# A change to a kernel

A Trainium2 kernel in raw Bass. Each change is traced through the code before it is run; then its result is given, and at the end why.

## The inputs

The reference program's inputs, by name, type and shape:

~~~text
L0_attn_x: float32 [8, 512, 128]
L0_attn_fw_Win: float32 [128, 512]
L0_attn_fw_convw: float32 [256, 4]
L0_attn_fw_convb: float32 [256]
L0_attn_fw_Wx: float32 [256, 40]
L0_attn_fw_Wdt: float32 [8, 256]
L0_attn_fw_bdt: float32 [256]
L0_attn_fw_Alog: float32 [256, 16]
L0_attn_fw_D: float32 [256]
L0_attn_fw_Wout: float32 [256, 128]
L0_attn_bw_Win: float32 [128, 512]
L0_attn_bw_convw: float32 [256, 4]
L0_attn_bw_convb: float32 [256]
L0_attn_bw_Wx: float32 [256, 40]
L0_attn_bw_Wdt: float32 [8, 256]
L0_attn_bw_bdt: float32 [256]
L0_attn_bw_Alog: float32 [256, 16]
L0_attn_bw_D: float32 [256]
L0_attn_bw_Wout: float32 [256, 128]
L0_attn_fwn_w: float32 [128]
L0_attn_fwn_b: float32 [128]
L0_attn_fin_w: float32 [128]
L0_attn_fin_b: float32 [128]
L0_attn_ff_W1: float32 [128, 256]
L0_attn_ff_b1: float32 [256]
L0_attn_ff_W2: float32 [256, 128]
L0_attn_ff_b2: float32 [128]
L0_ffn_w1_w: float32 [512, 128]
L0_ffn_w1_s: float32 [512]
L0_ffn_w2_w: float32 [512, 128]
L0_ffn_w2_s: float32 [512]
L0_ffn_h1_w: float32 [512, 512]
L0_ffn_h1_s: float32 [512]
L0_ffn_h2_w: float32 [512, 512]
L0_ffn_h2_s: float32 [512]
L0_ffn_w3_w: float32 [128, 512]
L0_ffn_w3_s: float32 [128]
L1_attn_wq: float32 [128, 1024]
L1_attn_wk_down: float32 [128, 64]
L1_attn_wv_down: float32 [128, 64]
L1_attn_wk_up: float32 [32, 128]
L1_attn_wv_up: float32 [32, 128]
L1_attn_wo: float32 [1024, 128]
L1_ffn_w_gate: float32 [128, 8]
L1_ffn_w1: float32 [8, 128, 256]
L1_ffn_w3: float32 [8, 128, 256]
L1_ffn_w2: float32 [8, 256, 128]
~~~

## The kernel

This version passes the check below. Parts that the changes do not touch are left out, as marked.

~~~python
from contextlib import ExitStack
import numpy as np
import concourse.bass as bass
from concourse import mybir
F32 = mybir.dt.float32
BF16 = mybir.dt.bfloat16
U32 = mybir.dt.uint32
ALU = mybir.AluOpType
ACT = mybir.ActivationFunctionType
AX = mybir.AxisListType
P = 128
T = 512
TT = T // P
D = 128
DI = 256
NH = DI // P
S = 16
R = 8
CU = P // S
NJ = 32 // CU
KC = 4
NU = NH * 16
HID = 512
NC = HID // P
HEADS, KV, LAT = 8, 2, 32
REP = HEADS // KV
E, EH = 8, 256
# ... lines 28 to 30 left out
C_ID, C_CEN, C_MEAN, C_RED, C_MASK, C_LT, C_SEL = 0, 128, 256, 384, 512, 640, 704
C_END = C_SEL + NJ * P
# ... lines 33 to 39 left out
        for part in range(3):
# ... lines 41 to 45 left out
PER = dict(
    x_in=16, stacked=16 * 48, stored=16,
    full_m=0, full=0, dt_full=64, du_full=64, y_red=16, att=8,
# ... lines 49 to 53 left out
    x3=1, lg=1, gmax=1, gexp=1, gates=1, ea=16, eh=16, eo=8, acc=8, mv=1, trs=1, outn=1,
    logv=7, dve_m=14, dve_r=11,
# ... lines 56 to 64 stand in the diff
def mamba_uses():
    uses = [("xT", "xT", 1)]
    for d in range(2):
# ... lines 68 to 75 stand in the diff
        return [(f"cen{n}", "norm", n + 1), (f"var{n}", "rstd", n + 1)]
    uses = [("mo0", "resid", 1), ("mo1", "resid", 2), ("cen0", "norm", 1), ("cen1", "norm", 2),
            ("var0", "rstd", 1), ("var1", "rstd", 2)]
    uses += [("ff0", "relu", 1), ("ff1", "relu", 2), ("ffo", "resid", 3)] + norm(2) + norm(3)
    for c in range(0, NC, 2):
        uses += [(f"a{c}", "a1", c + 1), (f"a{c + 1}", "a1", c + 2), (f"b{c}", "h0", c + 1), (f"b{c + 1}", "h0", c + 2)]
    uses += [(f"g1_{c}", "g1", c + 1) for c in range(NC)]
    uses += [(f"g2_{c}", "g2", c + 1) for c in range(NC)]
    uses += [("fo", "resid", 4)] + norm(4)
    for k in range(KV):
        uses += [(f"q{k}", "qT", k + 1), (f"k{k}", "kT", k + 1)]
    uses += [("v", "vlat", 1)]
    for j in range(HEADS * TT + 3):
        if j < HEADS * TT:
            uses += [(f"s{j}", "pexp", j + 1)]
        if j in (6, REP * TT + 6):
            uses += [(f"att{j // (REP * TT)}", "yT", j // (REP * TT) + 1)]
        if 2 <= j < HEADS * TT + 2:
            uses += [(f"t{j - 2}", "pt", j - 1)]
    uses += [("ao", "resid", 5)] + norm(5)
    uses += [("x3", "x3", 1), ("lg", "lg", 1)]
    for e in range(E + 1):
        if e < E:
            uses += [(f"ea{e}{c}", "ea", 2 * e + c + 1) for c in range(2)]
            uses += [(f"eb{e}{c}", "eh", 2 * e + c + 1) for c in range(2)]
        if e >= 1:
            uses += [(f"eo{e - 1}", "eo", e)]
    return uses
def place(uses, bank_of, before):
    placed, last, i = {}, dict(before), 0
    for name, semaphore, count in uses:
# ... lines 107 to 129 stand in the diff
    each = (sum(rest) + sum(mamba)) / SLOTS
    steps, done, k = [], 0.0, 0
    for n, m in enumerate(mamba):
        done += m
        steps.append(0)
        while k < len(rest) and (done + rest[k] / 2 <= each * (n + 1) or n == SLOTS - 1):
            done += rest[k]
            k += 1
# ... lines 138 to 145 stand in the diff
def alone(steps):
    for _ in steps:
        pass
def two_layer_kernel(nc, a, out):
    B = a["x"].shape[0]
    with ExitStack() as ctx:
        def sb(name, shape, dt=F32):
# ... lines 153 to 159 stand in the diff
        center = const[:, C_CEN:C_CEN + P]
        mean = const[:, C_MEAN:C_MEAN + P]
        sel = sb("sel", [P, NJ, P], BF16)
# ... lines 163 to 165 left out
        eps = sb("eps", [P, 1])
        one = sb("one", [P, 1])
        mhalf = sb("mhalf", [P, 1])
        tick = sb("tick", [P, 1])
# ... lines 170 to 175 left out
        A = [sb(f"A{d}", [P, NU]) for d in range(2)]
        wout = [sb(f"wout{d}", [P, NH, D]) for d in range(2)]
        nrm = sb("nrm", [P, 4])
        fb = sb("fb", [P, 3])
        fwb2 = sb("fwb2", [P, 1])
        ffw1 = sb("ffw1", [P, 2 * D])
        ffw2 = sb("ffw2", [P, 2, D])
        w1T = sb("w1T", [P, HID])
        w2T = sb("w2T", [P, HID])
        h1T = sb("h1T", [P, NC, HID])
        h2T = sb("h2T", [P, NC, HID])
        w3T = sb("w3T", [P, NC, D])
        sc = sb("sc", [P, 4, NC])
        s3 = sb("s3", [P, 1])
        wkd = sb("wkd", [P, KV, LAT])
        wkrep = sb("wkrep", [P, KV, REP, LAT])
        wvd = sb("wvd", [P, KV * LAT])
        wup = sb("wup", [LAT, 2, P])
        wupT = sb("wupT", [P, 2, LAT])
        wqk = sb("wqk", [P, HEADS, LAT])
        wvo = sb("wvo", [P, KV, D])
# ... lines 197 to 199 left out
        ew2 = sb("ew2", [P, E, 2, D])
        xtok = sb("xtok", [P, TT, D])
# ... lines 202 to 206 left out
        sz = [sb(f"sz{d}", [P, NH, T]) for d in range(2)]
        dtin = sb("dtin", [32 + R, T])
        brep = [sb(f"brep{d}", [P, T]) for d in range(2)]
        crep = [sb(f"crep{d}", [P, T]) for d in range(2)]
# ... lines 211 to 217 left out
        stk = sb("stk", [P, 2, 2, 4, T], BF16)
        dbu = sb("dbu", [P, 2, T])
        hst = sb("hst", [P, 3, T])
        hc = sb("hc", [P, 6, T])
        yg = tpos
        res = sb("res", [P, T])
        sq = sb("sq", [P, T])
        lnv = sb("lnv", [P, T])
        rstd = sb("rstd", [P, T])
        mix = sb("mix", [P, 4, T])
        nf, a1 = mix[:, 0:2, :], mix[:, 2:4, :]
        yy = sb("yy", [P, T])
        xn = sb("xn", [P, 2, T])
        qz = sb("qz", [P, REP, P])
        h0 = sb("h0", [P, NC, T])
        g1 = sb("g1", [P, NC, T])
# ... lines 234 to 239 left out
        x3 = yy[:].rearrange("p (n d) -> p n d", n=TT)
        gy = nf.rearrange("p e (n d) -> p e n d", n=TT)
# ... lines 242 to 254 stand in the diff
        zsum = sb("zsum", [P, HEADS * TT])
        rz = sb("rz", [P, HEADS * TT])
        lg = sb("lg", [P, TT, E])
# ... lines 258 to 268 left out
        lnv4 = sb("lnv4", [P, TT])
        rst4 = sb("rst4", [P, TT])
# ... lines 271 to 282 stand in the diff
            return 16 if name in ("x_in", "stacked", "stored") else 1
        def counts(b, ahead=0):
            def row(name, k):
                return b * PER[name] + (ahead * PER[name] + k + first(name))
            return row
        def out_rows(b):
            return out[bass.ds(b, 1)].rearrange("o (n p) d -> p (o n) d", p=P)
        def turned():
            yield from (("alog", d) for d in range(2))
            yield from (("w1", 0), ("w2", 0))
            yield from (("h1", c) for c in range(NC))
            yield from (("h2", c) for c in range(NC))
# ... lines 295 to 315 stand in the diff
                      (raw3, a["w3_w"]),
                      (wq, a["wq"]), (wup[:, 0, :], a["wk_up"]), (wup[:, 1, :], a["wv_up"]),
# ... lines 318 to 396 stand in the diff
                    for i, (l, r) in enumerate(zip(lhs, rhs)):
                        ins = pe.matmul(use(name)[rows, :], l, r, start=(i == 0), stop=(i == len(lhs) - 1))
                    ins.then_inc(sem["full_m"], 1)
# ... lines 400 to 404 left out
                def dt_product(hf):
                    d, h = divmod(hf, NH)
                    pe.wait_ge(sem["dtin"], row("dtin", d + 1))
                    rows = slice(32 * d, 32 * d + R)
                    product(f"dtp{hf}", [wdt[rows, h * P:(h + 1) * P]], [dtin[rows, :]])
                def spread(n):
                    d, m = divmod(n, NU)
# ... lines 412 to 432 stand in the diff
                        red = const[:, C_RED + 32 * j:C_RED + 32 * j + 32]
                        ins = pe.matmul(ps_y[32 * q:32 * q + 32, :], red, hc[:, (4 * k + q) % 6, :],
                                        start=(j == 0), stop=(j == 3))
                    ins.then_inc(sem["y_red"], 1)
                for slot in range(SLOTS):
                    if slot == 1:
                        pe.wait_ge(sem[M_USE["xT"][1][0]], row(*M_USE["xT"][1]))
                        pe.wait_ge(sem["x_in"], row("x_in", 16))
                        for n in range(TT):
                            ins = pe.transpose(use("xT")[:, n * P:(n + 1) * P], xtok[:, n, :], ident)
                        ins.then_inc(sem["full_m"], 1)
# ... lines 444 to 466 left out
            def rest(row):
# ... lines 468 to 471 left out
                    ins.then_inc(sem["full"], 1)
                def product(name, lhs, rhs):
                    o = claim(name)
                    for i, (l, r) in enumerate(zip(lhs, rhs)):
                        ins = pe.matmul(o[:], l, r, start=(i == 0), stop=(i == len(lhs) - 1))
                    done(ins)
                pe.wait_ge(sem["gated"], row("gated", 4))
# ... lines 479 to 481 left out
                for d in range(2):
                    pe.wait_ge(sem["resid"], row("resid", d + 1))
                    product(f"cen{d}", [center], [nf[:, d, :]])
# ... lines 485 to 492 stand in the diff
                    yield
                    pe.wait_ge(sem["sq"], row("sq", n + 1))
# ... lines 495 to 505 left out
                pe.wait_ge(sem["norm"], row("norm", 4))
# ... lines 507 to 511 left out
                for name, src, w in (("g1", "h0", h1T), ("g2", "g1", h2T)):
                    pe.wait_ge(sem[src], row(src, 4))
                    x_in = h0 if name == "g1" else g1
# ... lines 515 to 518 left out
                pe.wait_ge(sem["g2"], row("g2", 4))
# ... lines 520 to 522 left out
                pe.wait_ge(sem["norm"], row("norm", 5))
# ... lines 524 to 549 left out
                def values(g):
                    k, t = divmod(g, TT)
                    if t == 0:
                        claim(f"att{k}")
                        pe.wait_ge(sem["vlat"], row("vlat", 1))
                    pe.wait_ge(sem["pt"], row("pt", REP * (g + 1)))
                    for j in range(t + 1):
                        for r in range(REP):
                            ins = pe.matmul(ps_att[LAT * r:LAT * (r + 1), t * P:(t + 1) * P],
                                            vlat[:, j, k * LAT:(k + 1) * LAT], pt[:, r, j * P:(j + 1) * P],
                                            start=(j == 0), stop=(j == t))
                    ins.then_inc(sem["att"], 1)
# ... lines 562 to 573 left out
                pe.wait_ge(sem["norm"], row("norm", 6))
# ... lines 575 to 592 left out
                for e in range(E + 1):
# ... lines 594 to 598 left out
                    if e >= 1:
                        down(e - 1)
# ... lines 601 to 616 stand in the diff
                    return use(name)
                def dt_step(hf, k):
                    d, h = divmod(hf, NH)
                    if k == 0:
# ... lines 621 to 624 left out
                        act.activation(texp[:], tlog[:], ACT.Exp, scale=-1.0).then_inc(sem["expd"], 1)
# ... lines 626 to 628 left out
                        act.activation(tlog[:], texp[:], ACT.Ln, bias=one[:, 0:1]).then_inc(sem["logd"], 1)
                    elif k == 2:
                        act.wait_ge(sem["du"], row("du", hf + 1))
                        act.wait_ge(sem["stacked"], row("stacked", 16 * 12 * hf))
                        act.activation(parts[:, 0, :, :], dd[:], ACT.Copy).then_inc(sem["hi"], 1)
# ... lines 634 to 657 stand in the diff
                    for hf in range(2 * NH):
                        if slot in DT_SLOTS[hf]:
                            dt_step(hf, DT_SLOTS[hf].index(slot))
                    n = slot - PREP
                    if 0 <= n < UNITS:
                        d, m = divmod(n, NU)
                        half, j, q = m // 16, m % 16 // 4, m % 4
                        g = (4 * half + q) * NJ + j
                        act.wait_ge(sem["dt_full"], row("dt_full", n + 1))
# ... lines 667 to 672 left out
            def rest(row, out_row):
                def full(name):
                    act.wait_ge(sem["full"], row("full", R_USE[name][2] + 1))
                    return use(name)
                def square(n):
                    act.activation(sq[:], full(f"cen{n}")[:], ACT.Square).then_inc(sem["sq"], 1)
                def root(n):
                    act.activation(lnv[:], full(f"var{n}")[:], ACT.Ln, bias=eps[:, 0:1]).then_inc(sem["logv"], 1)
                    act.wait_ge(sem["norm"], row("norm", n))
                    act.wait_ge(sem["logv"], row("logv", n + 1))
# ... lines 683 to 694 stand in the diff
                                   ).then_inc(sem["relu"], 1)
# ... lines 696 to 728 left out
                for j in range(HEADS * TT + 3):
                    if j < HEADS * TT:
# ... lines 731 to 734 left out
                        act.activation(pexp[:, j % 2, 0:w], use(f"s{j}")[:, 0:w], ACT.Exp,
                                       bias=nmax[:, j:j + 1], accum_out=zsum[:, j:j + 1]
# ... lines 737 to 741 left out
                            act.wait_ge(sem["att"], row("att", k // REP))
# ... lines 743 to 753 left out
                for e in range(E + 1):
                    if e < E:
                        for i in (2 * e, 2 * e + 1):
                            if i >= 2:
                                act.wait_ge(sem["eh"], row("eh", i - 1))
                            act.activation(ea[:, i % 2, :], full(f"ea{e}{i % 2}")[:], ACT.Silu).then_inc(sem["ea"], 1)
# ... lines 760 to 764 left out
                act.activation(lnv4[:], mv[:, :, 1], ACT.Ln, bias=eps[:, 0:1]).then_inc(sem["logv"], 1)
                act.wait_ge(sem["logv"], row("logv", 7))
                act.activation(rst4[:], lnv4[:], ACT.Exp, scale=-0.5).then_inc(sem["trs"], 1)
                yield
# ... lines 769 to 786 stand in the diff
                for w in range(2):
                    cut = wx[d][:, :, R + S * w:R + S * (w + 1)]
# ... lines 789 to 811 stand in the diff
                    return use(name)
# ... lines 813 to 816 left out
                    dve.wait_ge(sem["dve_m"], row("dve_m", links[0]))
# ... lines 818 to 823 stand in the diff
                        dve.wait_ge(sem["expd"], row("expd", hf + 1))
                        dve.tensor_scalar(tsel[:], texp[:], SMALL, None, ALU.is_gt)
                    elif k == 1:
# ... lines 827 to 831 left out
                        dve.wait_ge(sem["lo"], row("lo", hf))
                        dve.tensor_tensor(dd[:, 0, :], tser[:], tpos[:], ALU.add).then_inc(sem["dt"], 1)
                        dve.wait_ge(sem["dt"], row("dt", hf + 1))
# ... lines 835 to 840 stand in the diff
                def scan(n):
                    dve.wait_ge(sem["dbu"], row("dbu", n + 1))
                    dve.wait_ge(sem["dA"], row("dA", n + 1))
                    dve.wait_ge(sem["hc"], row("hc", max(n - 2, 0)))
                    dve.tensor_tensor_scan(hst[:, n % 3, :], ps_dt[n % 2][:], dbu[:, n % 2, :], 0.0,
                                           ALU.mult, ALU.add).then_inc(sem["scan"], 1)
                def gate(hf):
                    d, h = divmod(hf, NH)
                    dve.wait_ge(sem["y_red"], row("y_red", 4 * hf + 4))
                    dve.scalar_tensor_tensor(yg[:], u[d][:, h, :], cols[d][:, 2, h:h + 1], ps_y[:],
                                             ALU.mult, ALU.add).then_inc(sem["yskip"], 1)
                    dve.wait_ge(sem["yskip"], row("yskip", hf + 1))
                    o = gT[d][:, h, :] if d == 0 else gT[d][:, h, ::-1]
                    dve.tensor_tensor(o, yg[:], sz[d][:, h, :], ALU.mult).then_inc(sem["gated"], 1)
                for slot in range(SLOTS):
# ... lines 856 to 858 left out
                    elif slot in (3, 5):
# ... lines 860 to 862 left out
                            dve.wait_ge(sem["full"], before("full", R_USE[f"mo{d}"][2] + 1))
# ... lines 864 to 874 left out
                        ins.then_inc(sem["conv"], 1)
                    elif slot in (6, 8):
                        d = slot // 2 - 3
                        dve.tensor_copy(dtin[32 * d:32 * d + R, :], full(f"dtin{d}")[32 * d:32 * d + R, :]
                                        ).then_inc(sem["dtin"], 1)
# ... lines 880 to 882 left out
                    n = slot - PREP
                    if 0 <= n < UNITS:
# ... lines 885 to 892 stand in the diff
                def full(name):
                    dve.wait_ge(sem["full"], row("full", R_USE[name][2] + 1))
                    return use(name)
                links = [0]
                def link(ins):
                    links[0] += 1
                    ins.then_inc(sem["dve_r"], 1)
# ... lines 900 to 913 stand in the diff
                dve.tensor_scalar(yy[:], nf[:, 0, :], nrm[:, 0:1], fwb2[:, 0:1], ALU.mult, ALU.add
# ... lines 915 to 923 left out
                dve.wait_ge(sem["norm"], row("norm", 3))
# ... lines 925 to 939 left out
                dve.wait_ge(sem["norm"], row("norm", 4))
# ... lines 941 to 955 left out
                        dve.wait_ge(sem["full"], row("full", R_USE[f"s{i - REP}"][2] + 1))
# ... lines 957 to 971 left out
                        dve.wait_ge(sem["att"], row("att", TT * (k + 1)))
                        dve.tensor_copy(yT[:, k, :], ps_att[:]).then_inc(sem["yT"], 1)
                    yield
                dve.wait_ge(sem["norm"], row("norm", 5))
# ... lines 976 to 1008 left out
                            dve.wait_ge(sem["full"], row("full", R_USE[f"eo{e - 2}"][2] + 1))
# ... lines 1010 to 1036 left out
                for n in range(TT):
                    ins = dve.tensor_scalar(otok[:, n, :], acc[:, n, :], mv[:, n, 0:1], rst4[:, n:n + 1],
                                            ALU.subtract, ALU.mult)
# ... lines 1040 to 1048 stand in the diff
            pool.memset(qz[:], 0.0)
            pool.memset(xpad[:, :, 0:KC - 1], 0.0).then_inc(w_set, 1)
            def mamba(row):
                def dt_step(hf, k):
                    if k == 0:
                        pool.wait_ge(sem["third"], row("third", hf + 1))
                        pool.tensor_tensor(tser[:], tser[:], texp[:], ALU.mult).then_inc(sem["series"], 1)
                    elif k == 2:
                        pool.wait_ge(sem["hi"], row("hi", hf + 1))
                        pool.tensor_tensor(dd[:], dd[:], parts[:, 0, :, :], ALU.subtract
                                           ).then_inc(sem["res"], 1)
                    elif k == 3:
                        pool.wait_ge(sem["mid"], row("mid", hf + 1))
                        pool.tensor_tensor(parts[:, 2, :, :], dd[:], parts[:, 1, :, :], ALU.subtract
                                           ).then_inc(sem["lo"], 1)
                for slot in range(SLOTS):
                    for hf in range(2 * NH):
                        if slot in DT_SLOTS[hf]:
                            dt_step(hf, DT_SLOTS[hf].index(slot))
                    n = slot - PREP - 1
                    if 0 <= n < UNITS:
                        pool.wait_ge(sem["scan"], row("scan", n + 1))
                        pool.wait_ge(sem["y_red"], row("y_red", max((n - 6) // 4 + 1, 0)))
                        pool.tensor_tensor(hc[:, n % 6, :], hst[:, n % 3, :], crep[n // NU][:], ALU.mult
# ... lines 1073 to 1079 stand in the diff
                        i = j - 1
                        w = (head(i)[1] + 1) * P
                        pool.wait_ge(sem["rz"], row("rz", i + 1))
                        if i >= 2:
                            pool.wait_ge(sem["full"], row("full", R_USE[f"t{i - 2}"][2] + 1))
                        pool.tensor_tensor(pn[:, i % 2, 0:w], pexp[:, i % 2, 0:w],
                                           rz[:, i:i + 1].broadcast_to([P, w]), ALU.mult).then_inc(sem["pn"], 1)
# ... lines 1087 to 1101 left out
                        yield
                yield
# ... lines 1104 to 1110 stand in the diff
    for pre in _PRE:
        if name.startswith(pre):
# ... lines 1113 to 1122 left out
    for name, value in list(inputs.items()) + [("const", constants())]:
# ... lines 1124 to 1132 left out
~~~

## The check

Each version is built for the chip and then run in the instruction-level simulator with its race detector on. The run must end, and the outputs must be finite and agree with the reference within bounds. A version can fail by a data race, a semaphore race, a deadlock, NaN or inf, wrong values, a read of memory that it has not written, or a refusal by the build. The simulator fills memory that was never written with NaN and refuses most reads of bytes that still belong to an earlier tile.

## Change 1, to the kernel above

~~~diff
--- before.py
+++ after.py
@@ -56,9 +56,10 @@
 )
 PREP, UNITS = 12, 2 * NU
 SLOTS = PREP + UNITS + 3
-DTP_SLOT = (7, 8, PREP + 10, PREP + 26)
-DT_SLOTS = ((7, 8, 9, 10), (PREP + 1, PREP + 2, PREP + 4, PREP + 5), (PREP + 12, PREP + 14, PREP + 16, PREP + 18),
-            (PREP + 28, PREP + 30, PREP + 32, PREP + 34))
+DTP_SLOT = (7, 8, PREP + 21, PREP + 37)
+DT_SLOTS = ((7, 8, 9, 10), (PREP + 1, PREP + 2, PREP + 4, PREP + 5), (PREP + 21, PREP + 22, PREP + 23, PREP + 24),
+            (PREP + 37, PREP + 38, PREP + 39, PREP + 40))
+GATES = (20, 36, 52, UNITS + 2)
 XKEEP_SLOT = PREP + 44
 def head(i):
     return i // (REP * TT), i // REP % TT, i % REP
@@ -68,8 +69,9 @@
         uses += [(f"xi{d}{h}", "xi", 2 * d + h + 1) for h in range(NH)]
         uses += [(f"z{d}{h}", "z", 2 * d + h + 1) for h in range(NH)]
     uses += [("dtin0", "dtin", 1), ("B0", "brep", 1), ("C0", "crep", 1), ("dtp0", "rpos", 1)]
-    uses += [("dtin1", "dtin", 2), ("B1", "brep", 2), ("C1", "crep", 2)]
-    uses += [(f"dtp{hf}", "rpos", hf + 1) for hf in range(1, 2 * NH)]
+    uses += [("dtin1", "dtin", 2), ("B1", "brep", 2), ("C1", "crep", 2), ("dtp1", "rpos", 2)]
+    uses += [(f"sums{hf - 2}", "yskip", hf - 1) if part == 0 else (f"dtp{hf}", "rpos", hf + 1)
+             for hf in (2, 3) for part in range(2)]
     return uses
 def rest_uses():
     def norm(n):
@@ -107,23 +109,23 @@
         bank = bank_of(i, name)
         placed[name] = (bank, last[bank], i)
         last[bank] = (semaphore, count)
-        i += name[:3] != "att"
+        i += name[:3] not in ("att", "sum")
     return placed, last
 def mamba_bank(i, name):
-    return "gm" if name[:3] == "dtp" else ("dt0", "dt1", "du")[i % 3]
+    return "y" if name[:3] in ("dtp", "sum") else ("dt0", "dt1", "du")[i % 3]
 def rest_bank(i, name):
     if name[:3] == "att":
         return "att"
-    if name[0] == "s" or name[0] == "t":
-        return "g0" if name[0] == "s" else "g1"
-    return ("g0", "g1", "att")[i % 3]
-M_USE, M_LAST = place(mamba_uses(), mamba_bank, dict(gm=("rpos", 0), dt0=("scan", 0), dt1=("scan", 0), du=("dbu", 0)))
-_, R_LAST = place(rest_uses(), rest_bank, dict(g0=None, g1=None, att=None))
+    if name[0] == "s":
+        return ("g0", "g2")[int(name[1:]) % 2]
+    return "g1" if name[0] == "t" else ("g0", "g1", "g2", "att")[i % 4]
+M_USE, M_LAST = place(mamba_uses(), mamba_bank, dict(y=("yskip", 0), dt0=("scan", 0), dt1=("scan", 0), du=("dbu", 0)))
+_, R_LAST = place(rest_uses(), rest_bank, dict(g0=None, g1=None, g2=None, att=None))
 R_USE, _ = place(rest_uses(), rest_bank, {bank: (semaphore, 0) for bank, (semaphore, _) in R_LAST.items()})
-PER["full_m"], PER["full"] = len(M_USE), len(R_USE) - 2
+PER["full_m"], PER["full"] = len(M_USE) - 2, len(R_USE) - 2
 ATT0, ATT1 = 1.2, 0.5
 def follow():
-    rest = [4, 2, 1, 1, 2, 2] + [1] * 4 + [2] * 4 + [4] * 8 + [4, 1, 1, 2, 2, 1]
+    rest = [4, 2, 2, 2, 2] + [1] * 4 + [2] * 4 + [4] * 8 + [4, 1, 1, 2, 2, 1]
     rest += [ATT0 + ATT1 * head(min(j, HEADS * TT - 1))[1] for j in range(HEADS * TT + 3)] + [2, 1, 1, 1] + [2, 2] + [2, 2, 2] * (E - 1) + [2] + [1, 1]
     mamba = [0.5, 0.5, 2, 2, 2, 2, 5, 1, 5, 0.5, 0.5, 0.5] + [0.8] * (SLOTS - PREP)
     assert len(mamba) == SLOTS
@@ -138,8 +140,9 @@
             steps[-1] += 1
     return steps
 FOLLOW = follow()
-def side_by_side(mamba, rest):
-    for steps in FOLLOW:
+TURN_STEPS = [2] + [0] * (PREP + 3) + [1] * 18 + [0] * (SLOTS - PREP - 22)
+def side_by_side(mamba, rest, steps_of_slot):
+    for steps in steps_of_slot:
         next(mamba)
         for _ in range(steps):
             next(rest)
@@ -153,7 +156,7 @@
             return ctx.enter_context(nc.sbuf_tensor("sb_" + name, shape, dt))
         def psum(name):
             return ctx.enter_context(nc.psum_tensor("ps_" + name, [P, T], F32))
-        bank = {name: psum(name) for name in ("dt0", "dt1", "du", "gm", "y", "g0", "g1", "att")}
+        bank = {name: psum(name) for name in ("dt0", "dt1", "du", "y", "g0", "g1", "g2", "att")}
         ps_dt, ps_du, ps_y, ps_att = [bank["dt0"], bank["dt1"]], bank["du"], bank["y"], bank["att"]
         const = sb("const", [P, C_SEL])
         ident = const[:, C_ID:C_ID + P]
@@ -242,13 +245,13 @@
         acc = res[:].rearrange("p (n d) -> p n d", n=TT)
         gT = u
         rawh1, rawh2 = h0[:], g1[:]
-        raw = stk[:].rearrange("p a b c t -> p (a b c t)").bitcast(F32)
-        raw1 = raw[:, 0:512].rearrange("p (c i) -> p c i", c=NC)
-        raw2 = raw[:, 512:1024].rearrange("p (c i) -> p c i", c=NC)
-        raw3 = raw[:, 1024:1536]
-        wo = raw[:, 1536:2560].rearrange("p (h n) -> p h n", h=HEADS)
-        wq = raw[:, 2560:3584]
-        wqT = xn[:, 0:2, :].rearrange("p c (h n) -> p (c h) n", h=4)
+        raw1 = res[:].rearrange("p (c i) -> p c i", c=NC)
+        raw2 = lnv[:].rearrange("p (c i) -> p c i", c=NC)
+        raw3 = yy[:]
+        rawsel = rstd[:]
+        wo = mix[:, 0:2, :].rearrange("p c (h n) -> p (c h) n", h=4)
+        wq = mix[:, 2:4, :].rearrange("p c n -> p (c n)")
+        wqT = xn[:].rearrange("p c (h n) -> p (c h) n", h=4)
         alog = [sq[0:NU, 0:P], sq[0:NU, P:2 * P]]
         vlat = sb("vlat", [P, TT, KV * LAT])
         nmax = sb("nmax", [P, HEADS * TT])
@@ -271,12 +274,13 @@
         otok = lnv[:].rearrange("p (n d) -> p n d", n=TT)
         sem = {n: ctx.enter_context(nc.semaphore(n)) for n in PER}
         w_in = ctx.enter_context(nc.semaphore("w_in"))
+        w_later = ctx.enter_context(nc.semaphore("w_later"))
         w_tp = ctx.enter_context(nc.semaphore("w_tp"))
         w_cp = ctx.enter_context(nc.semaphore("w_cp"))
         w_set = ctx.enter_context(nc.semaphore("w_set"))
         w_exp = ctx.enter_context(nc.semaphore("w_exp"))
         block = ctx.enter_context(nc.Block())
-        all_banks = list(bank.values())
+        turn_banks = [bank[name] for name in ("g0", "g1", "g2", "att")]
         def use(name):
             return bank[(M_USE if name in M_USE else R_USE)[name][0]]
         def first(name):
@@ -295,21 +299,23 @@
             yield from (("w3", 0), ("wq", 0), ("wq", 1), ("wup", 0), ("wqk", 0), ("wvo", 0), ("wvo", 1))
         TURNED = list(turned())
         TURN = {x: i for i, x in enumerate(TURNED)}
-        W_LOADS = 55
+        M_LOADS, R_LOADS = 18, 37
         @block.sync
         def _(sp):
-            loads = [(const[:], a["const"][:, 0:C_SEL]), (raw[:, 3584:4096], a["const"][:, C_SEL:C_END])]
+            loads = [(const[:], a["const"][:, 0:C_SEL]), (rawsel, a["const"][:, C_SEL:C_END])]
             for d, pre in enumerate(("fw", "bw")):
                 loads += [
                     (win[d][:], a[f"{pre}_Win"]),
                     (convw[d][:], a[f"{pre}_convw"].rearrange("(h p) k -> p h k", p=P)),
                     (wx[d][:], a[f"{pre}_Wx"].rearrange("(h p) k -> p h k", p=P)),
                     (wdt[32 * d:32 * d + R, :], a[f"{pre}_Wdt"]),
-                    (alog[d], a[f"{pre}_Alog"].rearrange("(g c) s -> g (c s)", c=CU)),
-                    (wout[d][:], a[f"{pre}_Wout"].rearrange("(h p) n -> p h n", p=P))]
+                    (alog[d], a[f"{pre}_Alog"].rearrange("(g c) s -> g (c s)", c=CU))]
                 loads += [(cols[d][:, i, :], a[f"{pre}_{v}"].rearrange("(h p) -> p h", p=P))
                           for i, v in enumerate(("convb", "bdt", "D"))]
-            loads += [(raw1, a["w1_w"].rearrange("(c p) i -> p c i", p=P)),
+            assert len(loads) == M_LOADS, len(loads)
+            later = [(wout[d][:], a[f"{pre}_Wout"].rearrange("(h p) n -> p h n", p=P))
+                     for d, pre in enumerate(("fw", "bw"))]
+            later += [(raw1, a["w1_w"].rearrange("(c p) i -> p c i", p=P)),
                       (raw2, a["w2_w"].rearrange("(c p) i -> p c i", p=P)),
                       (rawh1, a["h1_w"].rearrange("(c p) i -> p c i", p=P)),
                       (rawh2, a["h2_w"].rearrange("(c p) i -> p c i", p=P)),
@@ -318,79 +324,90 @@
                       (wo, a["wo"].rearrange("(h p) n -> p h n", p=P)),
                       (wkd[:], a["wk_down"].rearrange("p (k l) -> p k l", k=KV)),
                       (wvd[:], a["wv_down"]), (wgate[:], a["w_gate"])]
-            loads += [(nrm[:, i:i + 1], a[v].rearrange("(p o) -> p o", o=1))
+            later += [(nrm[:, i:i + 1], a[v].rearrange("(p o) -> p o", o=1))
                       for i, v in enumerate(("fwn_w", "fwn_b", "fin_w", "fin_b"))]
-            loads += [(fb[:, 0:2], a["ff_b1"].rearrange("(h p) -> p h", p=P)),
+            later += [(fb[:, 0:2], a["ff_b1"].rearrange("(h p) -> p h", p=P)),
                       (fb[:, 2:3], a["ff_b2"].rearrange("(p o) -> p o", o=1)),
                       (ffw1[:], a["ff_W1"]),
                       (ffw2[:], a["ff_W2"].rearrange("(h p) n -> p h n", p=P))]
-            loads += [(sc[:, i, :], a[v].rearrange("(c p) -> p c", p=P))
+            later += [(sc[:, i, :], a[v].rearrange("(c p) -> p c", p=P))
                       for i, v in enumerate(("w1_s", "w2_s", "h1_s", "h2_s"))]
-            loads += [(s3[:], a["w3_s"].rearrange("(p o) -> p o", o=1)),
+            later += [(s3[:], a["w3_s"].rearrange("(p o) -> p o", o=1)),
                       (ew1[:], a["ew1"].rearrange("e p h -> p e h")),
                       (ew3[:], a["ew3"].rearrange("e p h -> p e h"))]
-            loads += [(ew2[:, e, :, :], a["ew2"][e].rearrange("(c p) n -> p c n", p=P)) for e in range(E)]
-            assert len(loads) == W_LOADS, len(loads)
+            later += [(ew2[:, e, :, :], a["ew2"][e].rearrange("(c p) n -> p c n", p=P)) for e in range(E)]
+            assert len(later) == R_LOADS, len(later)
             for name in PER:
                 sp.sem_inc(sem[name], first(name))
             with nc.allow_non_contiguous_dma(reason="per-channel vectors, once"):
                 for dst, src in loads:
                     sp.dma_start(dst, src).then_inc(w_in, 16)
-            with sp.Fori(0, B) as b:
-                sp.dma_start(xtok[:], a["x"][bass.ds(b, 1)].rearrange("o (n p) d -> p (o n) d", p=P)
-                             ).then_inc(sem["x_in"], 16)
+                sp.dma_start(xtok[:], a["x"][0:1].rearrange("o (n p) d -> p (o n) d", p=P)).then_inc(sem["x_in"], 16)
+                for dst, src in later:
+                    sp.dma_start(dst, src).then_inc(w_later, 16)
+            def stacks(b):
                 for hf in range(2 * NH):
-                    cut = b * PER["lo"] + hf + 1 + first("lo")
-                    spread = b * PER["du_full"] + (max(16 * (hf - 1), 0) + first("du_full"))
-                    sp.compute_val(cut)
-                    sp.compute_val(spread)
+                    cut = b * PER["lo"] + (hf + 1 + first("lo"))
+                    spread = b * PER["dt_full"] + (max(16 * (hf - 1), 0) + first("dt_full"))
+                    for value in (cut, spread):
+                        if not isinstance(value, int):
+                            sp.compute_val(value)
                     sp.wait_ge(sem["lo"], cut)
-                    sp.wait_ge(sem["du_full"], spread)
+                    sp.wait_ge(sem["dt_full"], spread)
                     for part in range(3):
                         for q in range(4):
                             sp.dma_start(stk[32 * part:32 * part + 32, hf % 2, :, q, :],
                                          parts[32 * q:32 * q + 32, part, :, :]
                                          ).then_inc(sem["stacked"], 16)
+            with sp.Fori(0, B - 1) as b:
+                stacks(b)
+                sp.dma_start(xtok[:], a["x"][1:][bass.ds(b, 1)].rearrange("o (n p) d -> p (o n) d", p=P)
+                             ).then_inc(sem["x_in"], 16)
+            stacks(B - 1)
         @block.tensor
         def _(pe):
-            pe.wait_ge(w_in, 16 * W_LOADS)
-            pe.wait_ge(w_set, 3)
-            for i, (kind, c) in enumerate(TURNED):
-                o = all_banks[i % 8]
-                if i >= 8:
-                    pe.wait_ge(w_cp, i - 7)
-                if kind == "alog":
-                    pe.wait_ge(w_exp, c + 1)
-                    ins = pe.transpose(o[:, 0:NU], alog[c], ident[0:NU, 0:NU])
-                elif kind in ("w1", "w2"):
-                    src = raw1 if kind == "w1" else raw2
-                    for k in range(NC):
-                        ins = pe.transpose(o[:, k * P:(k + 1) * P], src[:, k, :], ident)
-                elif kind in ("h1", "h2"):
-                    src = rawh1 if kind == "h1" else rawh2
-                    for k in range(NC):
-                        ins = pe.transpose(o[:, k * P:(k + 1) * P], src[:, k, c * P:(c + 1) * P], ident)
-                elif kind == "w3":
-                    for k in range(NC):
-                        ins = pe.transpose(o[:, k * P:(k + 1) * P], raw3[:, k * P:(k + 1) * P], ident)
-                elif kind == "wq":
-                    for k in range(NC):
-                        h = 4 * c + k
-                        ins = pe.transpose(o[:, k * P:(k + 1) * P], wq[:, h * P:(h + 1) * P], ident)
-                elif kind == "wup":
-                    for k in range(2):
-                        ins = pe.transpose(o[:, k * LAT:(k + 1) * LAT], wup[:, k, :], ident[0:LAT, 0:LAT])
-                elif kind == "wqk":
-                    pe.wait_ge(w_cp, TURN["wup", 0] + 1)
-                    for h in range(HEADS):
-                        ins = pe.matmul(o[:, h * LAT:(h + 1) * LAT], wqT[:, h, :], wupT[:, 0, :],
-                                        start=True, stop=True)
-                elif kind == "wvo":
-                    for r in range(REP):
-                        ins = pe.matmul(o[LAT * r:LAT * (r + 1), 0:D], wupT[:, 1, :], wo[:, REP * c + r, :],
-                                        start=True, stop=True)
-                ins.then_inc(w_tp, 1)
-            pe.wait_ge(w_cp, len(TURNED))
+            def turn_weights():
+                for i, (kind, c) in enumerate(TURNED):
+                  o = turn_banks[i % 4]
+                  if i == 2:
+                      pe.wait_ge(w_later, 16 * R_LOADS)
+                  if i >= 4:
+                      pe.wait_ge(w_cp, i - 3)
+                  if kind == "alog":
+                      pe.wait_ge(w_exp, c + 1)
+                      ins = pe.transpose(o[:, 0:NU], alog[c], ident[0:NU, 0:NU])
+                  elif kind in ("w1", "w2"):
+                      src = raw1 if kind == "w1" else raw2
+                      for k in range(NC):
+                          ins = pe.transpose(o[:, k * P:(k + 1) * P], src[:, k, :], ident)
+                  elif kind in ("h1", "h2"):
+                      src = rawh1 if kind == "h1" else rawh2
+                      for k in range(NC):
+                          ins = pe.transpose(o[:, k * P:(k + 1) * P], src[:, k, c * P:(c + 1) * P], ident)
+                  elif kind == "w3":
+                      for k in range(NC):
+                          ins = pe.transpose(o[:, k * P:(k + 1) * P], raw3[:, k * P:(k + 1) * P], ident)
+                  elif kind == "wq":
+                      for k in range(NC):
+                          h = 4 * c + k
+                          ins = pe.transpose(o[:, k * P:(k + 1) * P], wq[:, h * P:(h + 1) * P], ident)
+                  elif kind == "wup":
+                      for k in range(2):
+                          ins = pe.transpose(o[:, k * LAT:(k + 1) * LAT], wup[:, k, :], ident[0:LAT, 0:LAT])
+                  elif kind == "wqk":
+                      pe.wait_ge(w_cp, TURN["wup", 0] + 1)
+                      for h in range(HEADS):
+                          ins = pe.matmul(o[:, h * LAT:(h + 1) * LAT], wqT[:, h, :], wupT[:, 0, :],
+                                          start=True, stop=True)
+                  elif kind == "wvo":
+                      for r in range(REP):
+                          ins = pe.matmul(o[LAT * r:LAT * (r + 1), 0:D], wupT[:, 1, :], wo[:, REP * c + r, :],
+                                          start=True, stop=True)
+                  ins.then_inc(w_tp, 1)
+                  yield
+                pe.wait_ge(w_cp, len(TURNED))
+                yield
+            pe.wait_ge(w_in, 16 * M_LOADS)
             def mamba(row):
                 def product(name, lhs, rhs, rows=slice(0, P)):
                     pe.wait_ge(sem[M_USE[name][1][0]], row(*M_USE[name][1]))
@@ -412,21 +429,23 @@
                     half, j, q = m // 16, m % 16 // 4, m % 4
                     if n % 16 == 0:
                         pe.wait_ge(sem["stacked"], row("stacked", 16 * 12 * (n // 16 + 1)))
+                    if n == 0:
+                        pe.wait_ge(sem[M_LAST["du"][0]], row(*M_LAST["du"]))
+                    else:
+                        pe.wait_ge(sem["dbu"], row("dbu", n))
+                    pe.matmul(ps_du[:], sel[0:96, j, :], stk[0:96, half, 1, q, :],
+                              start=True, stop=True).then_inc(sem["du_full"], 1)
                     if n < 2:
                         pe.wait_ge(sem[M_LAST[f"dt{n}"][0]], row(*M_LAST[f"dt{n}"]))
                     else:
                         pe.wait_ge(sem["scan"], row("scan", n - 1))
                     pe.matmul(ps_dt[n % 2][:], sel[0:96, j, :], stk[0:96, half, 0, q, :],
                               start=True, stop=True).then_inc(sem["dt_full"], 1)
-                    if n == 0:
-                        pe.wait_ge(sem[M_LAST["du"][0]], row(*M_LAST["du"]))
-                    else:
-                        pe.wait_ge(sem["dbu"], row("dbu", n))
-                    pe.matmul(ps_du[:], sel[0:96, j, :], stk[0:96, half, 1, q, :],
-                              start=True, stop=True).then_inc(sem["du_full"], 1)
                 def reduce(k):
                     hf, j = divmod(k, 4)
-                    if j == 0:
+                    if j == 0 and hf < 3:
+                        pe.wait_ge(sem["rpos"], row("rpos", hf + 2))
+                    elif j == 0:
                         pe.wait_ge(sem["yskip"], row("yskip", hf))
                     pe.wait_ge(sem["hc"], row("hc", 4 * k + 4))
                     for q in range(4):
@@ -485,8 +504,8 @@
                 yield
                 for d in range(2):
                     pe.wait_ge(sem["sq"], row("sq", d + 1))
-                    product(f"var{d}", [mean], [sq[:]])
-                    yield
+                    product(f"var{d}", [mean], [(sq, yy)[d][:]])
+                yield
                 def norm(n, src_sem, k):
                     pe.wait_ge(sem[src_sem], row(src_sem, k))
                     product(f"cen{n}", [center], [res[:]])
@@ -601,16 +620,17 @@
                         yield
                 yield
                 yield
-            alone(mamba(counts(0)))
+            pe.wait_ge(w_set, 2)
+            side_by_side(mamba(counts(0)), turn_weights(), TURN_STEPS)
             with pe.Fori(0, B - 1) as b:
-                side_by_side(mamba(counts(b, 1)), rest(counts(b)))
+                side_by_side(mamba(counts(b, 1)), rest(counts(b)), FOLLOW)
             alone(rest(counts(B - 1)))
         @block.scalar
         def _(act):
-            act.wait_ge(w_in, 16 * W_LOADS)
+            act.wait_ge(w_in, 16 * M_LOADS)
             for d in range(2):
                 act.activation(alog[d], alog[d], ACT.Exp).then_inc(w_exp, 1)
-            act.wait_ge(w_set, 3)
+            act.wait_ge(w_set, 2)
             def mamba(row):
                 def full(name):
                     act.wait_ge(sem["full_m"], row("full_m", M_USE[name][2] + 1))
@@ -634,24 +654,27 @@
                     elif k == 3:
                         act.wait_ge(sem["res"], row("res", hf + 1))
                         act.activation(parts[:, 1, :, :], dd[:], ACT.Copy).then_inc(sem["mid"], 1)
+                def silus(d):
+                    act.wait_ge(sem["gated"], row("gated", 0))
+                    for h in range(NH):
+                        act.activation(sz[d][:, h, :], full(f"z{d}{h}")[:], ACT.Silu).then_inc(sem["z"], 1)
+                    act.wait_ge(sem["conv"], row("conv", d + 1))
+                    act.activation(u[d][:], u[d][:], ACT.Silu).then_inc(sem["u"], 1)
                 for slot in range(SLOTS):
                     if slot == 1:
                         act.activation(xT[:], full("xT")[:], ACT.Copy).then_inc(sem["xT"], 1)
                     elif slot in (2, 4):
                         d = slot // 2 - 1
+                        if d == 1:
+                            silus(0)
                         act.wait_ge(sem["conv"], row("conv", d))
                         for h in range(NH):
                             act.activation(xpad[:, h, KC - 1:], full(f"xi{d}{h}")[:], ACT.Copy
                                            ).then_inc(sem["xi"], 1)
-                    elif slot in (3, 5):
-                        d = slot // 2 - 1
-                        act.wait_ge(sem["gated"], row("gated", 0))
-                        for h in range(NH):
-                            act.activation(sz[d][:, h, :], full(f"z{d}{h}")[:], ACT.Silu).then_inc(sem["z"], 1)
-                        act.wait_ge(sem["conv"], row("conv", d + 1))
-                        act.activation(u[d][:], u[d][:], ACT.Silu).then_inc(sem["u"], 1)
                     elif slot in (6, 8):
                         d = slot // 2 - 3
+                        if d == 0:
+                            silus(1)
                         act.wait_ge(sem["hc"], row("hc", 0))
                         act.activation(brep[d][:], full(f"B{d}")[:], ACT.Copy).then_inc(sem["brep"], 1)
                         act.activation(crep[d][:], full(f"C{d}")[:], ACT.Copy).then_inc(sem["crep"], 1)
@@ -683,12 +706,16 @@
                     act.activation(rstd[:], lnv[:], ACT.Exp, scale=-0.5).then_inc(sem["rstd"], 1)
                 yield
                 act.wait_ge(sem["stored"], row("stored", 0))
-                square(0)
-                yield
-                root(0)
-                square(1)
-                yield
-                root(1)
+                act.activation(sq[:], full("cen0")[:], ACT.Square).then_inc(sem["sq"], 1)
+                act.activation(yy[:], full("cen1")[:], ACT.Square).then_inc(sem["sq"], 1)
+                yield
+                act.activation(lnv[:], full("var0")[:], ACT.Ln, bias=eps[:, 0:1]).then_inc(sem["logv"], 1)
+                act.activation(res[:], full("var1")[:], ACT.Ln, bias=eps[:, 0:1]).then_inc(sem["logv"], 1)
+                act.wait_ge(sem["norm"], row("norm", 0))
+                act.wait_ge(sem["logv"], row("logv", 1))
+                act.activation(rstd[:], lnv[:], ACT.Exp, scale=-0.5).then_inc(sem["rstd"], 1)
+                act.wait_ge(sem["logv"], row("logv", 2))
+                act.activation(res[:], res[:], ACT.Exp, scale=-0.5).then_inc(sem["rstd"], 1)
                 yield
                 for h in range(2):
                     act.activation(hrel[:, h, :], full(f"ff{h}")[:], ACT.Relu, bias=fb[:, h:h + 1]
@@ -769,18 +796,20 @@
                 act.wait_ge(sem["outn"], row("outn", 1))
                 act.dma_start(out_row, otok).then_inc(sem["stored"], 16)
                 yield
+            act.wait_ge(w_cp, 2)
             alone(mamba(counts(0)))
+            act.wait_ge(w_later, 16 * R_LOADS)
             with act.Fori(0, B - 1) as b:
-                side_by_side(mamba(counts(b, 1)), rest(counts(b), out_rows(b)))
+                side_by_side(mamba(counts(b, 1)), rest(counts(b), out_rows(b)), FOLLOW)
             alone(rest(counts(B - 1), out_rows(B - 1)))
             act.wait_ge(sem["stored"], 16 * B + first("stored"))
         @block.vector
         def _(dve):
             dve.memset(eps[:], EPS)
             dve.memset(mhalf[:], -0.5)
-            dve.memset(one[:], 1.0).then_inc(w_set, 1)
-            dve.wait_ge(w_in, 16 * W_LOADS)
-            dve.tensor_copy(sel[:], raw[:, 3584:4096].rearrange("p (j m) -> p j m", j=NJ))
+            dve.memset(one[:], 1.0)
+            dve.wait_ge(w_in, 16 * M_LOADS)
+            dve.tensor_copy(sel[:], rawsel.rearrange("p (j m) -> p j m", j=NJ))
             dve.tensor_copy(identb[:], ident)
             dve.tensor_copy(maskb[:], const[:, C_MASK:C_MASK + P])
             for d in range(2):
@@ -789,23 +818,29 @@
                     for h in range(NH):
                         dve.tensor_copy(wbc[d][:, h, w, :].rearrange("p (c s) -> p c s", c=CU),
                                         cut[:, h, :].unsqueeze(1).broadcast_to([P, CU, S]))
-            for k in range(KV):
-                dve.tensor_copy(wkrep[:, k, :, :], wkd[:, k, :].unsqueeze(1).broadcast_to([P, REP, LAT]))
-            dve.tensor_scalar(fwb2[:], nrm[:, 1:2], 2.0, None, ALU.mult).then_inc(w_set, 1)
-            for i, (kind, c) in enumerate(TURNED):
-                o = all_banks[i % 8]
-                dve.wait_ge(w_tp, i + 1)
-                if kind == "alog":
-                    ins = dve.tensor_scalar(A[c][:], o[:, 0:NU], -1.0, None, ALU.mult)
-                else:
-                    dst, n = {"w1": (w1T[:], HID), "w2": (w2T[:], HID), "h1": (h1T[:, c, :], HID),
-                              "h2": (h2T[:, c, :], HID), "w3": (w3T[:].rearrange("p c n -> p (c n)"), HID),
-                              "wq": (wqT[:, 4 * (c % 2):4 * (c % 2) + 4, :].rearrange("p h n -> p (h n)"), HID),
-                              "wup": (wupT[:].rearrange("p a n -> p (a n)"), 2 * LAT),
-                              "wqk": (wqk[:].rearrange("p h l -> p (h l)"), HEADS * LAT),
-                              "wvo": (wvo[:, c % KV, :], D)}[kind]
-                    ins = dve.tensor_copy(dst, o[:, 0:n])
-                ins.then_inc(w_cp, 1)
+            dve.memset(tick[:], 0.0).then_inc(w_set, 1)
+            def turned_out():
+                for i, (kind, c) in enumerate(TURNED):
+                    o = turn_banks[i % 4]
+                    if i == 2:
+                        dve.wait_ge(w_later, 16 * R_LOADS)
+                        for k in range(KV):
+                            dve.tensor_copy(wkrep[:, k, :, :], wkd[:, k, :].unsqueeze(1).broadcast_to([P, REP, LAT]))
+                        dve.tensor_scalar(fwb2[:], nrm[:, 1:2], 2.0, None, ALU.mult)
+                    dve.wait_ge(w_tp, i + 1)
+                    if kind == "alog":
+                        ins = dve.tensor_scalar(A[c][:], o[:, 0:NU], -1.0, None, ALU.mult)
+                    else:
+                        dst, n = {"w1": (w1T[:], HID), "w2": (w2T[:], HID), "h1": (h1T[:, c, :], HID),
+                                  "h2": (h2T[:, c, :], HID), "w3": (w3T[:].rearrange("p c n -> p (c n)"), HID),
+                                  "wq": (wqT[:, 4 * (c % 2):4 * (c % 2) + 4, :].rearrange("p h n -> p (h n)"), HID),
+                                  "wup": (wupT[:].rearrange("p a n -> p (a n)"), 2 * LAT),
+                                  "wqk": (wqk[:].rearrange("p h l -> p (h l)"), HEADS * LAT),
+                                  "wvo": (wvo[:, c % KV, :], D)}[kind]
+                        ins = dve.tensor_copy(dst, o[:, 0:n])
+                    ins.then_inc(w_cp, 1)
+                    yield
+                yield
             def mamba(row, before=None):
                 def full(name):
                     dve.wait_ge(sem["full_m"], row("full_m", M_USE[name][2] + 1))
@@ -818,6 +853,7 @@
                 def dt_step(hf, k):
                     d, h = divmod(hf, NH)
                     if k == 0:
+                        dve.wait_ge(sem["gated"], row("gated", max(hf - 1, 0)))
                         dve.wait_ge(sem["absd"], row("absd", hf + 1))
                         dve.tensor_scalar(tpos[:], use(f"dtp{hf}")[:], cols[d][:, 1, h:h + 1], 0.0,
                                           ALU.add, ALU.max).then_inc(sem["rpos"], 1)
@@ -835,6 +871,7 @@
                         dve.tensor_tensor(dd[:, 1, :], dd[:, 0, :], u[d][:, h, :], ALU.mult
                                           ).then_inc(sem["du"], 1)
                 def drive(n):
+                    dve.wait_ge(sem["scan"], row("scan", max(n - 1, 0)))
                     dve.wait_ge(sem["du_full"], row("du_full", n + 1))
                     dve.tensor_tensor(dbu[:, n % 2, :], ps_du[:], brep[n // NU][:], ALU.mult
                                       ).then_inc(sem["dbu"], 1)
@@ -885,8 +922,8 @@
                         drive(n)
                     if 1 <= n <= UNITS:
                         scan(n - 1)
-                    if n > 16 and n % 16 == 6 or n == UNITS + 2:
-                        gate((n - 4) // 16 - 1 if n < UNITS else 3)
+                    if n in GATES:
+                        gate(GATES.index(n))
                     yield
                 assert links[0] == PER["dve_m"], links
             def rest(row):
@@ -900,14 +937,14 @@
                     dve.wait_ge(sem["dve_r"], row("dve_r", links[0]))
                 def scaled(n, dst):
                     dve.wait_ge(sem["rstd"], row("rstd", n + 1))
-                    return dve.tensor_tensor(dst, use(f"cen{n}")[:], rstd[:], ALU.mult).then_inc(sem["norm"], 1)
+                    root = res if n == 1 else rstd
+                    return dve.tensor_tensor(dst, use(f"cen{n}")[:], root[:], ALU.mult).then_inc(sem["norm"], 1)
                 dve.wait_ge(sem["xkeep"], row("xkeep", 1))
                 for d in range(2):
                     dve.tensor_tensor(nf[:, d, :], full(f"mo{d}")[:], xkept[:], ALU.add).then_inc(sem["resid"], 1)
                 yield
                 yield
                 scaled(0, nf[:, 0, :])
-                yield
                 scaled(1, nf[:, 1, :])
                 dve.wait_ge(sem["norm"], row("norm", 2))
                 link(dve.tensor_tensor(nf[:, 0, :], nf[:, 0, :], nf[:, 1, :], ALU.add))
@@ -1040,9 +1077,9 @@
                 ins.then_inc(sem["outn"], 1)
                 yield
                 assert links[0] == PER["dve_r"], links
-            alone(mamba(counts(0)))
+            side_by_side(mamba(counts(0)), turned_out(), TURN_STEPS)
             with dve.Fori(0, B - 1) as b:
-                side_by_side(mamba(counts(b, 1), counts(b)), rest(counts(b)))
+                side_by_side(mamba(counts(b, 1), counts(b)), rest(counts(b)), FOLLOW)
             alone(rest(counts(B - 1)))
         @block.gpsimd
         def _(pool):
@@ -1073,7 +1110,7 @@
                                            ).then_inc(sem["hc"], 1)
                     yield
             def rest(row):
-                for _ in range(28):
+                for _ in range(27):
                     yield
                 for j in range(HEADS * TT + 3):
                     if 1 <= j <= HEADS * TT:
@@ -1104,7 +1141,7 @@
                 yield
             alone(mamba(counts(0)))
             with pool.Fori(0, B - 1) as b:
-                side_by_side(mamba(counts(b, 1)), rest(counts(b)))
+                side_by_side(mamba(counts(b, 1)), rest(counts(b)), FOLLOW)
             alone(rest(counts(B - 1)))
 _PRE = {"L0_attn_": "", "L0_ffn_": "", "L1_attn_": "", "L1_ffn_": ""}
 def _short(name):
~~~

### Trace

1. Hunks in order.
- `DTP_SLOT` and `DT_SLOTS` for hf 2, 3 move to n=21.., 37..; `GATES` is new.
- `mamba_uses` adds `sums0/1`; `dtp*` moves to bank `y`; `gm` becomes `g2`; rest rotates four banks; `s{j}` alternates g0/g2.
- `follow` loses one step; `TURN_STEPS` is new.
- Raw weights alias `res`, `lnv`, `yy`, `rstd`, `mix`.
- New `w_later` and `turn_banks`; loads split 18/37; the x load moves; `stacks` waits on `dt_full`.
- PE turning becomes a generator; `spread` issues du before dt; `reduce` waits on `rpos`; `var1` reads `yy`.
- ACT: silus move, norms 0 and 1 use `yy` and `res`, new waits on `w_cp` and `w_later`.
- DVE: `tick` memset, `turned_out`, waits on `gated` and `scan`, `root`.
- Pool idles 27 steps.

2. Counts.
- Loads: 2+2×(5+3)=18, and 55−18=37.
- `w_set`: DVE now increments once (`tick`), pool once. The waits ask for 2, the total, so no partial set meets them.
- `TURNED` has 2+2+4+4+7=19 items; each generator yields 20 times.
- `TURN_STEPS` sums to 2+18=20, and its length is 1+15+18+45=79=`SLOTS`.
- `full_m`: 21 uses less two sums gives 19 products.
- Rest steps: PE, ACT, DVE, pool and `follow` each lose one. Step 1 holds cen and the squares; step 2 holds var, the roots and `scaled`.

3. Aliases and shapes.
- `res`, `lnv`, `yy` and `rstd` hold 512 fp32 each, matching raw1–3 and the 512 `sel` columns.
- `mix[:,0:2]` merges c (step 512) with h (4×128), giving 8×128. `wq` is 1024 wide.
- DVE reads `rawsel` after `w_in`. ACT first writes `rstd` after `w_set` 2.
- PE reads raw1–3, `wo` and `wq` after `pe.wait_ge(w_later, 592)` at i=2.
- Rest overwrites them only after a `full` count, which follows `pe.wait_ge(w_cp, 19)` at slot 33.
- `fwb2` and `wkrep` are written at i=2, ahead of later `w_cp` increments on DVE, so the same chain covers them.
- What `xkept` aliases is left out.

4. Can turning block the first mamba?
- Slot 0: PE waits `w_exp` 1, 2, which ACT gives before its waits on `w_set` and `w_cp` 2. DVE gives `w_set` before entering slot 0.
- i=2..18 run in slots 16..32. i=4 reuses g0 after `w_cp` 1; i=18 reuses g2 after `w_cp` 15.
- `wqk` (i=16) waits `w_cp` 16, given in DVE's previous slot, which also covers `wqT` (counts 14, 15).
- All later loads are issued before SP's first wait in `stacks`.
- Mamba uses dt0, dt1, du and y, disjoint from `turn_banks`. No cycle forms.

5. Bank y now serves both `dtp` and the sums. The claim chain is dtp0←(`yskip`,0), dtp1←(`rpos`,1), dtp2←(`yskip`,1), dtp3←(`yskip`,2).
- `reduce(0)` waits `rpos` 2, given at n=1. DVE's read follows `absd`, so ACT's read of the bank is also finished.
- `reduce(4)` waits `rpos` 3 and `reduce(8)` waits `rpos` 4; `reduce(12)` waits `yskip` 3.
- Could `reduce(4)` stand before dtp2 on PE and wait for ever? The calling lines are left out.
- The passing code bounds the position. Gate 0 came after `drive(22)` and `reduce(4)` waited on it, so with `spread(n)` in slot n it sits at n≥22. `reduce(15)` must fit by n=66, which gives n=4k+6.
- The order is then reduce(3) at 18, gate(0) at 20, dtp2 at 21, reduce(4) at 22. Likewise 34, 36, 37, 38, then 50, 52, 54.
- Every wait points to the same or an earlier slot.

6. Written-bits in y. `dtp` uses `start` on its single matmul. `reduce` sets `start=(j == 0)` per 32-partition output. The Trainium skill page "PSUM — Partial Sum Buffer" states that such a flag clears only the quadrants written, and warns against different row tiles writing one bank together. dtp0 (rows 0..7) and dtp1 (rows 32..39) are separated by `rpos` 1, and dtp2/3 by `yskip`.

7. `yg = tpos`.
- gate(0) reads `yg` at n=20 and `dt_step(2,0)` overwrites `tpos` at n=21, behind the new `gated` wait of 1.
- hf=3 waits 2 (gate at 36). hf=0 and hf=1 wait for the previous row's four gates.
- In the other direction, gate(1) writes after the k=1 read at n=22, which DVE itself awaited through `dt`.
- The `parts` of hf=2 are done at n=24 and needed at n=32; hf=3 at 40, needed at 48.

8. Swapped `spread`. The old order let `du_full` imply the `scan` wait, and that link is gone.
- `drive(n)` writes `dbu[n%2]`, last read by scan(n−2), which is count n−1. The new wait asks exactly that, and scan(n−2) is already issued.
- n=0 asks for the previous row's 64.
- SP overwrites half hf%2 after `dt_full` 16(hf−1). dt is now the later matmul, and the Trainium skill page "TensorE: Matmul & The Clock Gate" states that matmuls end in program order, so the du read is over too.

9. x loads. Row 0 loads once after `loads`; row b+1 loads after `stacks(b)`, behind `lo` 4, as far past the slot-1 transposes as before. `a["x"][1:][bass.ds(b, 1)]` with b≤B−2 stays in bounds. `stacks(B - 1)` passes ints and skips `compute_val`.

10. Moved silus. ACT's mamba order is unchanged; only the slot differs.
- xi11 (dt0) waits `z` 1, now given at the start of slot 4.
- B0 and C0 wait `z` 3 and 4, given at the start of slot 6, before ACT waits for B0.
- PE's slot lines are left out. The weights of 5 at slots 6 and 8 place those products there, so no slot-5 wait on slot-6 work shows.

11. Norms 0 and 1.
- Banks: mo0 g0, mo1 g1, cen0 g2, cen1 att, var0 g0 (`resid` 1), var1 g1 (`resid` 2), ff0 g2 (`norm` 1), ff1 att (`norm` 2).
- ACT writes `yy` (x3) and `res` (acc) after `stored` 0, which follows the previous `outn`.
- The in-place Exp on `res` waits `logv` 2; `scaled(1)` waits `rstd` 2.
- DVE rewrites `yy` after `norm` 2, hence after var1 read it, and rewrites `res` later still.
- Two `sq`, two `logv` and two `rstd` increments remain, so the totals hold.

12. Attention and experts.
- Only `s{j}` names begin with "s" in rest, so `int(name[1:])` parses.
- v (i=36) takes g0, so s0 waits `vlat` 1; s1 on g2 waits `qT` 2; s_j waits `pexp` j−1; att0 waits `kT` 2.
- After attention i=101: ao g1 (`pt` 32), var5 att (`yT` 2).
- Claims now reach four uses back, a weaker wait. An SBUF order that leaned on the old claim would be lost, but the printed reuses have their own waits (`eh` i−1, `full` of `eo{e-2}` and `t{i-2}`). The `pexp` wait lines are left out.

13. No printed line gives a fault: counts agree, and each reuse has a wait. The riskiest new access is dtp2/dtp3 writing bank y between accumulation groups, closed by the `yskip` claim in `product` and by `pe.wait_ge(sem["rpos"], row("rpos", hf + 2))`. The residual risk is an order lost through the looser bank claims in unprinted lines, which would show as a data race. The forecast is a pass.

Verdict before the run: it passes the check (chance of passing: 66 in 100).

### Result

The version passed the check.

## Why change 1 passed

A near version failed with a data race:

~~~text
RaceCondition: Single-core race (core 0)
WRITE(sb_dbu) without proper synchronization with prior op READ(sb_dbu) which is DVE instruction #55, but this WRITE is only synchronized with DVE instructions through #54.
Prior Instruction I-4565 : DVE TensorScalarPtr wait:S[hc]>=1 out=[dt.float32@sb_hst_set+512:[[1536, 128], [1, 512]]] in=[dt.float32@ps_dt1_set:[[512, 128], [1, 512]], 0, dt.float32@sb_dbu_set+512:[[1024, 128], [1, 512]]] op0=AluOpType.mult reverse0=False op1=AluOpType.add reverse1=False apply_transpose=False is_tensor_scalar_addr=False is_scalar_tensor_tensor=True is_tensor_tensor_scan=True negate_second_output=False  update:S[scan]++1
[cut]
~~~

From that version to this one:

~~~diff
--- before.py
+++ after.py
@@ -854,4 +854,5 @@
                     d, h = divmod(hf, NH)
                     if k == 0:
+                        dve.wait_ge(sem["gated"], row("gated", max(hf - 1, 0)))
                         dve.wait_ge(sem["absd"], row("absd", hf + 1))
                         dve.tensor_scalar(tpos[:], use(f"dtp{hf}")[:], cols[d][:, 1, h:h + 1], 0.0,
@@ -871,4 +872,5 @@
                                           ).then_inc(sem["du"], 1)
                 def drive(n):
+                    dve.wait_ge(sem["scan"], row("scan", max(n - 1, 0)))
                     dve.wait_ge(sem["du_full"], row("du_full", n + 1))
                     dve.tensor_tensor(dbu[:, n % 2, :], ps_du[:], brep[n // NU][:], ALU.mult
~~~

The riskiest place was `dbu`. `drive(n)` writes `dbu[:, n % 2, :]`, which `scan(n - 2)` last read, and both run on DVE.

Before the change `drive` had no wait on `scan`. It was protected through PE: `spread(n)` waited on `row("scan", n - 1)`, issued the dt matmul, and only then the du matmul that gives `du_full`. The change issues du first, behind `row("dbu", n)` alone, so `du_full` no longer implies the scan. The new line `dve.wait_ge(sem["scan"], row("scan", max(n - 1, 0)))` restores that order directly.

The near version lacks this line, and also the `gated` wait in `dt_step`, which guards `tpos` and is not what the message reports. Its message names I-4565, a scan that reads `ps_dt1` and `sb_dbu_set+512`, writes `sb_hst_set+512` and waits `S[hc]>=1`. Odd n with n ≤ 2 makes it `scan(1)`. The write is not printed; `drive` is the only printed writer of `dbu`, and `drive(3)` is the next writer of that half. It was synchronized only through #54, and the scan is #55.

The message shows that issue order on DVE does not order a write after an earlier read; a wait or an explicit drain must. The Trainium skill page "VectorE: DVE Perf Modes" states a same-engine hazard for read-after-write. The write-after-read case on the chip is not run.

The trace in hindsight. The forecast was right. Step 8 decided it: it saw that the swap in `spread` cut the link from `scan` to `du_full`, and matched the new wait to `scan(n - 2)`. Step 13 ranked bank y riskiest; the near version broke at `dbu`.

Step 6 is false in "dtp1 (rows 32..39)": `divmod(1, NH)` gives d=0, so dtp1 reads rows 0..7, and dtp2 and dtp3 read rows 32..39.

Step 5 inferred the `reduce` slots (n=4k+6) from left-out lines, step 10 placed PE's products from the `follow` weights, and steps 3 and 12 lacked the `xkept` and `pexp` lines. The pass settles these doubts in the simulator only.

To carry over. When two matmuls that each wait and increment are swapped, list what the consumer of each semaphore learned through the old order, and check that a direct wait replaces it. This includes a double-buffered tile such as `dbu` that is read and rewritten on the same engine.
